# A change to a kernel

A Trainium2 kernel in Tile for eight cores. Each change is traced through the code before it is run; then its result is given, and at the end why.

## The inputs

From the reference program:

~~~python
kernel_name = 'mk_adj_preln_d1_adj_r2_1bc152'
_drawn_inputs = setup_float32
def setup_float32(seed: int=0):
    np.random.seed(seed)
    _w = jnp.asarray
    def _rec_inputs():
        import jax
        import jax.numpy as jnp
        _gk = jax.random.key(0)
        x = -0.0002928 + 1 * jax.random.normal(jax.random.fold_in(_gk, 1), (4096, 256), jnp.float32)
        _w = (1.0 + jnp.arange(4096, dtype=jnp.float32)) ** (-0.5)
        _w = _w / _w.mean()
        _pij = jnp.clip(0.00195312 * _w[:, None] * _w[None, :], 0.0, 1.0)
        _a = jax.random.uniform(jax.random.fold_in(_gk, 2), (4096, 4096)) < _pij
        _a = jnp.logical_or(_a, jnp.swapaxes(_a, -1, -2))
        _a = jnp.logical_or(_a, jnp.eye(4096, dtype=bool))
        _af = _a.astype(jnp.float32)
        _af = _af * jax.random.uniform(jax.random.fold_in(_gk, 3), (4096, 4096), jnp.float32, 0.05, 5.41998)
        adj = _af
        return (x, adj)
    x, adj = _rec_inputs()
    def _L0_gnn_setup():
        import jax, jax.numpy as jnp
        import numpy as np
        N = 4096
        D = 256
        key = jax.random.key(0)
        ks = jax.random.split(key, 6)
        s = 1.0 / np.sqrt(D)
        return {'x': jax.random.normal(ks[0], (N, D), jnp.float32), 'spatial_encoding': jax.random.normal(ks[1], (N, N), jnp.float32), 'edge_encoding': jax.random.normal(ks[2], (N, N), jnp.float32), 'Wq': jax.random.normal(ks[3], (D, D), jnp.float32) * s, 'bq': jnp.zeros((D,), jnp.float32), 'Wk': jax.random.normal(ks[4], (D, D), jnp.float32) * s, 'bk': jnp.zeros((D,), jnp.float32), 'Wv': jax.random.normal(ks[5], (D, D), jnp.float32) * s, 'bv': jnp.zeros((D,), jnp.float32)}
    _L0_gnn_all = _L0_gnn_setup()
    _L0_gnn_in = {k: v for k, v in _L0_gnn_all.items() if k in ('Wq', 'bq', 'Wk', 'bk', 'Wv', 'bv')}
    del _L0_gnn_all
    return {'x': x, 'adj': adj, 'L0_gnn_Wq': _L0_gnn_in['Wq'], 'L0_gnn_bq': _L0_gnn_in['bq'], 'L0_gnn_Wk': _L0_gnn_in['Wk'], 'L0_gnn_bk': _L0_gnn_in['bk'], 'L0_gnn_Wv': _L0_gnn_in['Wv'], 'L0_gnn_bv': _L0_gnn_in['bv']}
def setup_float32(seed=0):
    import zlib
    import numpy as np
    out = dict(_drawn_inputs(seed))
    spreads = {'L0_gnn_bq': (0.0, 0.71), 'L0_gnn_bk': (0.0, 0.8), 'L0_gnn_bv': (0.0, 0.1)}
    factors = {}
    for name, (base, spread) in spreads.items():
        noise = np.random.default_rng([zlib.crc32(name.encode()), seed]).standard_normal(out[name].shape)
        drawn = base * np.exp(spread * noise) if base else spread * noise
        out[name] = jnp.asarray(drawn.astype(out[name].dtype))
    for name, factor in factors.items():
        out[name] = (out[name] * factor).astype(out[name].dtype)
    return out
def setup_inputs():
    return {k: jnp.asarray(v).astype(jnp.bfloat16) for k, v in setup_float32(0).items()}
~~~

## The kernel

This version passes the check below.

~~~python
import concourse.bass as bass
from concourse import mybir
from concourse.masks import make_identity
F32 = mybir.dt.float32
BF16 = mybir.dt.bfloat16
U32 = mybir.dt.uint32
ALU = mybir.AluOpType
ACTF = mybir.ActivationFunctionType
AX = mybir.AxisListType
ENG = mybir.EngineType
GROUPS = [list(range(8))]
def input_shard_spec():
    return {}
def kernel(tc, ins, outs):
    nc = tc.nc
    x, adj = ins["x"], ins["adj"]
    Wq, bq, Wk = ins["L0_gnn_Wq"], ins["L0_gnn_bq"], ins["L0_gnn_Wk"]
    Wv, bv = ins["L0_gnn_Wv"], ins["L0_gnn_bv"]
    out = outs[0]
    pid_sp = nc.sync.partition_id()
    pid_act = nc.scalar.partition_id()
    def after(one, other):
        tc.add_manual_dep(
            one.ins, other.ins.name,
            mybir.DependencyInfo(mybir.DependencyClass.Sync, mybir.DependencyReason.DATA), reason="dma order",
        )
    with (
        tc.tile_pool(name="const", bufs=1) as cp,
        tc.tile_pool(name="work", bufs=3) as wp,
        tc.tile_pool(name="psS", bufs=3, space=bass.MemoryType.PSUM) as psS,
        tc.tile_pool(name="psO", bufs=1, space=bass.MemoryType.PSUM) as psO,
        tc.tile_pool(name="psM", bufs=1, space=bass.MemoryType.PSUM) as psM,
        tc.manual_schedule(engines={ENG.PE, ENG.Activation, ENG.DVE, ENG.SP}),
    ):
        def big(name):
            return psS.tile([128, 1024], F32, name=name, tag="s")
        def small(name, shape=(128, 4), dt=F32):
            return psM.tile(list(shape), dt, name=name, tag="m")
        xq = cp.tile([128, 2, 2, 256], BF16, name="xq")
        xv = x[:, :].rearrange("(a r b i p) d -> b a i r (p d)", a=4, r=8, b=2, i=32, p=2)
        for b in range(2):
            eng, pid = (nc.sync, pid_sp) if b == 0 else (nc.scalar, pid_act)
            eng.dma_start(
                out=xq[:, b].rearrange("q p d -> q (p d)"),
                in_=xv[b][:, :, bass.ds(pid, 1), :].rearrange("a i r e -> a i (r e)"),
            )
        wq_sb = cp.tile([128, 2, 256], BF16, name="wq_sb")
        wk_sb = cp.tile([128, 2, 256], BF16, name="wk_sb")
        wv_sb = cp.tile([128, 2, 256], BF16, name="wv_sb")
        brow = cp.tile([1, 256], BF16, name="brow")
        bvb = cp.tile([128, 256], BF16, name="bvb")
        nc.sync.dma_start(out=wq_sb[:], in_=Wq[:, :].rearrange("(h p) d -> p h d", p=128))
        nc.sync.dma_start(out=wk_sb[:], in_=Wk[:, :].rearrange("(h p) d -> p h d", p=128))
        nc.sync.dma_start(out=brow[:], in_=bq[:].rearrange("(o d) -> o d", o=1))
        nc.sync.dma_start(out=wv_sb[:], in_=Wv[:, :].rearrange("(h p) d -> p h d", p=128))
        eps = cp.tile([128, 1], F32, name="eps")
        nc.vector.memset(eps[:], 1e-5)
        ones = cp.tile([1, 8], BF16, name="ones")
        nc.vector.memset(ones[:], 1.0)
        junk = cp.tile([128, 2], F32, name="junk")
        nc.scalar.activation(out=junk[:, 0:1], in_=eps[:], func=ACTF.Sqrt)
        ident = cp.tile([128, 128], BF16, name="ident")
        make_identity(nc, ident[:])
        identf = cp.tile([128, 128], F32, name="identf")
        make_identity(nc, identf[:])
        m2i = cp.tile([4, 4], F32, name="m2i")
        nc.gpsimd.tensor_scalar(out=m2i[:], in0=identf[0:4, 0:4], scalar1=-2.0, scalar2=None, op0=ALU.mult)
        V_own = cp.tile([128, 4, 257], BF16, name="V_own")
        nc.gpsimd.memset(V_own[:, :, 256:257], 1.0)
        adj_sb = [cp.tile([128, 4, 1024], BF16, name=f"adj{m}") for m in range(4)]
        av = adj[:, :].rearrange("(t r b j p) (a k) -> b p t a j r k", t=4, r=8, b=2, j=32, p=2, a=4)
        def load_adj(m, t):
            return nc.sync.dma_start(
                out=adj_sb[m][:, t, :],
                in_=av[m // 2, m % 2, t][:, :, bass.ds(pid_sp, 1), :].rearrange("a j r k -> a j (r k)"),
            )
        for t in range(4):
            load_adj(0, t)
        nc.sync.dma_start(out=bvb[:], in_=bv[:].rearrange("(o d) -> o d", o=1).to_broadcast([128, 256]))
        A = cp.tile([128, 2, 256], BF16, name="A")
        aps = big("aps")
        for mh in range(2):
            for kh in range(2):
                nc.tensor.matmul(
                    aps[:, 256 * mh : 256 * mh + 256], lhsT=wq_sb[:, kh, 128 * mh : 128 * mh + 128],
                    rhs=wk_sb[:, kh, :], start=(kh == 0), stop=(kh == 1),
                )
        hT_own = cp.tile([128, 2, 2, 128, 2], BF16, name="hT_own")
        sts, mvs, sds, rss, hns = [], [], [], [], []
        for m in range(4):
            sts.append(wp.tile([128, 6], F32, name="st", tag="st", bufs=4))
            mvs.append(wp.tile([128, 2], F32, name="mv", tag="mv", bufs=4))
            sds.append(wp.tile([128, 1], F32, name="sd", tag="sd", bufs=4))
            rss.append(wp.tile([128, 1], F32, name="rs", tag="rs", bufs=4))
            hns.append(wp.tile([128, 256], BF16, name="hn", tag="hn", bufs=4))
        def ln_stats(m):
            nc.vector.bn_stats(out=sts[m][:], in_=xq[:, m // 2, m % 2, :])
            nc.vector.bn_aggr(out=mvs[m][:], in_=sts[m][:])
            nc.scalar.activation(out=sds[m][:], in_=mvs[m][:, 1:2], func=ACTF.Sqrt, bias=eps[:], scale=1.0)
        def ln_scale(m):
            nc.vector.reciprocal(out=rss[m][:], in_=sds[m][:])
            nc.vector.tensor_scalar(
                out=hns[m][:], in0=xq[:, m // 2, m % 2, :], scalar1=mvs[m][:, 0:1], scalar2=rss[m][:],
                op0=ALU.subtract, op1=ALU.mult,
            )
        def ln_flip(m):
            hps = psS.tile([128, 2, 128], BF16, name="hps", tag="s")
            for dh in range(2):
                nc.tensor.transpose(hps[:, dh, :], hns[m][:, 128 * dh : 128 * dh + 128], ident[:])
            return nc.scalar.activation(out=hT_own[:, m // 2, :, :, m % 2], in_=hps[:], func=ACTF.Relu)
        ln_stats(0)
        ln_stats(1)
        nc.scalar.copy(out=A[:].rearrange("d h e -> d (h e)"), in_=aps[:, 0:512])
        bps = small("bps")
        for h in range(2):
            nc.tensor.matmul(
                bps[:, h : h + 1], lhsT=brow[:, 128 * h : 128 * h + 128], rhs=ones[:, 0:1], start=True, stop=True
            )
        ln_scale(0)
        ln_stats(2)
        ln_scale(1)
        ln_flip(0)
        ln_stats(3)
        ln_scale(2)
        ln_flip(1)
        bqc = cp.tile([128, 2], BF16, name="bqc")
        ln_scale(3)
        nc.vector.tensor_copy(out=bqc[:], in_=bps[:, 0:2])
        ln_flip(2)
        bp = cp.tile([128, 2], F32, name="bp")
        bps2 = small("bps2")
        last_relu = ln_flip(3)
        nc.scalar.activation(out=junk[:, 1:2], in_=sds[3][:], func=ACTF.Exp)
        for eh in range(2):
            for kh in range(2):
                nc.tensor.matmul(
                    bps2[:, eh : eh + 1], lhsT=wk_sb[:, kh, 128 * eh : 128 * eh + 128], rhs=bqc[:, kh : kh + 1],
                    start=(kh == 0), stop=(kh == 1),
                )
        nc.vector.tensor_copy(out=bp[:], in_=bps2[:, 0:2])
        qp = cp.tile([128, 2, 2, 128, 2], BF16, name="qp")
        def q_proj(b):
            qps = big("qps")
            for eh in range(2):
                for dh in range(2):
                    nc.tensor.matmul(
                        qps[:, 256 * eh : 256 * eh + 256], lhsT=A[:, dh, 128 * eh : 128 * eh + 128],
                        rhs=hT_own[:, b, dh].rearrange("d c p -> d (c p)"), start=(dh == 0), stop=(dh == 1),
                    )
            for eh in range(2):
                nc.vector.tensor_scalar(
                    out=qp[:, eh, b].rearrange("e c p -> e (c p)"), in0=qps[:, 256 * eh : 256 * eh + 256],
                    scalar1=bp[:, eh : eh + 1], scalar2=1.0 / 32.0, op0=ALU.add, op1=ALU.mult,
                )
        q_proj(0)
        wvT = cp.tile([128, 2, 256], BF16, name="wvT")
        wps = small("wps", (128, 2, 256), BF16)
        for vh in range(2):
            for dh in range(2):
                nc.tensor.transpose(
                    wps[:, dh, 128 * vh : 128 * vh + 128], wv_sb[:, vh, 128 * dh : 128 * dh + 128], ident[:]
                )
        nc.scalar.copy(out=wvT[:], in_=wps[:])
        q_proj(1)
        def v_proj(b):
            vps = psO.tile([128, 512], F32, name="vps", tag="O")
            for p in range(2):
                for dh in range(2):
                    nc.tensor.matmul(
                        vps[:, 256 * p : 256 * p + 256], lhsT=hT_own[:, b, dh, :, p], rhs=wvT[:, dh, :],
                        start=(dh == 0), stop=(dh == 1),
                    )
            nc.scalar.copy(
                out=V_own[:, 2 * b : 2 * b + 2, 0:256], in_=vps[:].rearrange("q (p v) -> q p v", p=2)
            )
        hT = cp.tile([128, 8, 2, 2, 4, 64], BF16, name="hT")
        V = cp.tile([128, 8, 4, 257], BF16, name="V")
        xb = cp.tile([128, 4, 256], F32, name="xb")
        Stile, mxs, Sbs, PTs, Os, nms, sums = {}, {}, {}, {}, {}, {}, {}
        def qk_half(m, t, b):
            bq_, pq = m // 2, m % 2
            if (m, t) not in Stile:
                Stile[m, t] = big("S")
                Sbs[m, t] = wp.tile([128, 1024], F32, name="sb", tag="sb", bufs=9)
            if (m, b) not in mxs:
                mxs[m, b] = wp.tile([128, 4], F32, name=f"mx{b}", tag=f"mx{b}")
            S = Stile[m, t]
            for dh in range(2):
                for a in range(4):
                    nc.tensor.matmul(
                        S[32 * a : 32 * a + 32, 512 * b : 512 * b + 512],
                        lhsT=qp[:, dh, bq_, 32 * t : 32 * t + 32, pq],
                        rhs=hT[:, :, b, dh, a, :],
                        start=(dh == 0), stop=(dh == 1), tile_position=(0, 32 * a),
                    )
        def add_half(m, t, b):
            nc.vector.tensor_tensor_reduce(
                out=Sbs[m, t][:, 512 * b : 512 * b + 512], in0=Stile[m, t][:, 512 * b : 512 * b + 512],
                in1=adj_sb[m][:, t, :].rearrange("q (r b c) -> q r b c", r=8, b=2)[:, :, b, :],
                scale=1.0, scalar=(-3.0e38 if b == 0 else mxs[m, 0][:, t : t + 1]),
                op0=ALU.add, op1=ALU.max, accum_out=mxs[m, b][:, t : t + 1],
            )
        def qk(m, t):
            qk_half(m, t, 0)
            qk_half(m, t, 1)
        def add(m, t):
            add_half(m, t, 0)
            add_half(m, t, 1)
        def mx_flip(m):
            mps = small("mps", (4, 128))
            nc.tensor.transpose(mps[:], mxs[m, 1][:], identf[:])
            mr = wp.tile([4, 4, 32], F32, name="mr", tag="mr")
            mr1 = wp.tile([4, 32], F32, name="mr1", tag="mr1")
            nc.vector.tensor_reduce(
                out=mr1[:], in_=mps[:].rearrange("t (a j) -> t j a", a=4), axis=AX.X, op=ALU.max
            )
            nc.vector.tensor_copy(out=mr[:], in_=mr1[:].unsqueeze(1).to_broadcast([4, 4, 32]))
            sums[m] = mr
        def mx_back(m):
            nps = small("nps")
            nc.tensor.matmul(nps[:], lhsT=sums[m][:].rearrange("t a j -> t (a j)"), rhs=m2i[:], start=True, stop=True)
            nms[m] = wp.tile([128, 4], F32, name="nm", tag="nm")
            nc.scalar.copy(out=nms[m][:], in_=nps[:])
        Ps = {}
        def exps(m):
            PTs[m] = cp.tile([128, 16, 4, 32], U32, name=f"PT{m}")
            for t in range(4):
                P = wp.tile([128, 1024], BF16, name="P", tag="P", bufs=5)
                Ps[m, t] = P
                nc.scalar.activation(out=P[:], in_=Sbs[m, t][:], func=ACTF.Exp, bias=nms[m][:, t : t + 1], scale=2.0)
        def flip(m, t):
            nc.vector.transpose(
                out=PTs[m][:, :, t, :], in_=Ps[m, t][:].bitcast(U32).rearrange("q (b i) -> q b i", i=32)
            )
        def values(m, ks):
            PTb = PTs[m][:].bitcast(BF16).rearrange("k b t (j p) -> k b (t j) p", p=2)
            if m not in Os:
                Os[m] = psO.tile([128, 512], F32, name="O", tag="O")
            for k in ks:
                b, r, p = k // 16, (k // 2) % 8, k % 2
                nc.tensor.matmul(
                    Os[m][:, 0:257], lhsT=PTb[:, 8 * b + r, :, p], rhs=V[:, r, 2 * b + p, :],
                    start=(k == 0), stop=(k == 31),
                )
        every = cp.tile([128, 4, 8, 256], BF16, name="every")
        ob = cp.tile([128, 4, 256], BF16, name="ob")
        def norm(m):
            ri = wp.tile([128, 1], F32, name="ri", tag="ri")
            nc.vector.reciprocal(out=ri[:], in_=Os[m][:, 256:257])
            nc.vector.scalar_tensor_tensor(
                out=ob[:, m, :], in0=Os[m][:, 0:256], scalar=ri[:], in1=xb[:, m, :], op0=ALU.mult, op1=ALU.add
            )
        with tc.collective(replica_groups=GROUPS, shared_outs=[hT[:], V[:]], sems=4) as cc:
            s = cc.sems
            n, trig = [], []
            for b in range(2):
                n.append(cc.remote_dma_broadcast_einops(
                    hT[:, :, b].rearrange("d r h a c -> d r (h a c)"),
                    hT_own[:, b].rearrange("d h c p -> d (h c p)"),
                    remote_sem=s[b], repeat="R p f -> S p R f",
                ))
                trig.append(cc.last_trigger)
            for k in range(2):
                cc.wait_inc(s[k], n[k], acquire=[hT[:, :, k]])
            for t in range(2):
                after(load_adj(1, t), last_relu)
            for t in range(3):
                qk_half(0, t, 0)
                add_half(0, t, 0)
            for b in range(2):
                v_proj(b)
                n.append(cc.remote_dma_broadcast_einops(
                    V[:, :, 2 * b : 2 * b + 2].rearrange("d r m c -> d r (m c)"),
                    V_own[:, 2 * b : 2 * b + 2].rearrange("d m c -> d (m c)"),
                    remote_sem=s[2 + b], repeat="R p f -> S p R f",
                ))
                trig.append(cc.last_trigger)
            for t in (2, 3):
                after(load_adj(1, t), trig[2])
            for k in range(2, 4):
                cc.wait_inc(s[k], n[k], acquire=[V[:, :, 2 * k - 4 : 2 * k - 2]])
            after(load_adj(2, 0), trig[3])
            for t in (1, 2, 3):
                load_adj(2, t)
            for t in range(4):
                load_adj(3, t)
        nc.gpsimd.tensor_tensor(
            out=xb[:], in0=xq[:].rearrange("q b p d -> q (b p) d"),
            in1=bvb[:].unsqueeze(1).to_broadcast([128, 4, 256]), op=ALU.add,
        )
        ov = out[:, :].rearrange("(a r b i p) d -> b p r a i d", a=4, r=8, b=2, i=32, p=2)
        with tc.collective(replica_groups=GROUPS, shared_outs=[every[:]], sems=4) as cc:
            def ship(m):
                n = cc.remote_dma_broadcast_einops(
                    every[:, m], ob[:, m, :], remote_sem=cc.sems[m], repeat="R p f -> S p R f"
                )
                cc.wait_inc(cc.sems[m], n, acquire=[every[:, m]])
                for r in range(8):
                    eng = nc.scalar if m == 3 and r % 2 else nc.sync
                    eng.dma_start(out=ov[m // 2, m % 2, r], in_=every[:, m, r])
            for t in range(3):
                qk_half(0, t, 1)
                add_half(0, t, 1)
            qk(0, 3)
            add(0, 3)
            qk(1, 0)
            add(1, 0)
            qk(1, 1)
            mx_flip(0)
            qk(1, 2)
            mx_back(0)
            exps(0)
            add(1, 1)
            add(1, 2)
            qk(1, 3)
            add(1, 3)
            flip(0, 0)
            flip(0, 1)
            qk(2, 0)
            mx_flip(1)
            qk(2, 1)
            mx_back(1)
            exps(1)
            add(2, 0)
            flip(0, 2)
            flip(0, 3)
            values(0, range(32))
            add(2, 1)
            flip(1, 0)
            qk(2, 2)
            flip(1, 1)
            add(2, 2)
            qk(2, 3)
            flip(1, 2)
            flip(1, 3)
            add(2, 3)
            values(1, range(16))
            norm(0)
            ship(0)
            mx_flip(2)
            qk(3, 0)
            add(3, 0)
            mx_back(2)
            exps(2)
            qk(3, 1)
            add(3, 1)
            values(1, range(16, 32))
            qk(3, 2)
            flip(2, 0)
            add(3, 2)
            flip(2, 1)
            qk(3, 3)
            add(3, 3)
            norm(1)
            ship(1)
            flip(2, 2)
            flip(2, 3)
            mx_flip(3)
            values(2, range(16))
            mx_back(3)
            exps(3)
            values(2, range(16, 32))
            for t in range(4):
                flip(3, t)
            norm(2)
            ship(2)
            values(3, range(32))
            norm(3)
            ship(3)
~~~

## The check

Each version is built for the chip and then run in the instruction-level simulator with its race detector on. The run must end, and the outputs must be finite and agree with the reference within bounds. A version can fail by a data race, a semaphore race, a deadlock, NaN or inf, wrong values, a read of memory that it has not written, or a refusal by the build. The simulator fills memory that was never written with NaN and refuses most reads of bytes that still belong to an earlier tile. Tile gives a tile its slot at its first write; tiles of one tag take their slots in the order in which the code first writes them, while other ready work may be reordered; a deadlock over slots is found when the kernel is built. The race detector takes semaphore waits and drains, with what follows from them, as order. Queue order serves between TensorE's matmuls and transposes, except in the row-tile case below; on another engine it does not order a compute instruction's write after an earlier compute instruction's read, whatever the distance. It also counts as data races, when nothing orders them, two engines on one PSUM bank and 32-partition quadrant, reads included; two matmuls from different row tiles of one tiling mode into one bank and quadrant; and two Pool instructions in which different Q7 cores both read or both write the same 16 partitions, the cores being counted from each operand's start partition. A wait on an engine's compute instruction covers its earlier compute instructions. Most reads of SBUF or PSUM bytes last written under another tensor's name are refused, padding included.

## Change 1, to the kernel above

~~~diff
--- before.py
+++ after.py
@@ -58,7 +58,14 @@
         ones = cp.tile([1, 8], BF16, name="ones")
         nc.vector.memset(ones[:], 1.0)
         junk = cp.tile([128, 2], F32, name="junk")
-        nc.scalar.activation(out=junk[:, 0:1], in_=eps[:], func=ACTF.Sqrt)
+        nc.scalar.activation(out=junk[:, 0:1], in_=eps[:], func=ACTF.Exp)
+        zeros = cp.tile([128, 512], BF16, name="zeros")
+        nc.vector.memset(zeros[:], 0.0)
+        warm = psO.tile([128, 512], F32, name="warm", tag="O")
+        def keep_busy(n, cols=512):
+            for _ in range(n):
+                nc.tensor.matmul(warm[:, 0:cols], lhsT=zeros[:, 0:128], rhs=zeros[:, 0:cols], start=True, stop=True)
+        keep_busy(9)
         ident = cp.tile([128, 128], BF16, name="ident")
         make_identity(nc, ident[:])
         identf = cp.tile([128, 128], F32, name="identf")
@@ -86,19 +93,21 @@
                     rhs=wk_sb[:, kh, :], start=(kh == 0), stop=(kh == 1),
                 )
         hT_own = cp.tile([128, 2, 2, 128, 2], BF16, name="hT_own")
-        sts, mvs, sds, rss, hns = [], [], [], [], []
+        sts, mvs, rss, hns = [], [], [], []
         for m in range(4):
             sts.append(wp.tile([128, 6], F32, name="st", tag="st", bufs=4))
             mvs.append(wp.tile([128, 2], F32, name="mv", tag="mv", bufs=4))
-            sds.append(wp.tile([128, 1], F32, name="sd", tag="sd", bufs=4))
             rss.append(wp.tile([128, 1], F32, name="rs", tag="rs", bufs=4))
             hns.append(wp.tile([128, 256], BF16, name="hn", tag="hn", bufs=4))
         def ln_stats(m):
             nc.vector.bn_stats(out=sts[m][:], in_=xq[:, m // 2, m % 2, :])
+        def ln_rstd(m):
             nc.vector.bn_aggr(out=mvs[m][:], in_=sts[m][:])
-            nc.scalar.activation(out=sds[m][:], in_=mvs[m][:, 1:2], func=ACTF.Sqrt, bias=eps[:], scale=1.0)
+        def ln_pow(m):
+            nc.gpsimd.tensor_scalar(
+                out=rss[m][:], in0=mvs[m][:, 1:2], scalar1=1e-5, scalar2=-0.5, op0=ALU.add, op1=ALU.pow
+            )
         def ln_scale(m):
-            nc.vector.reciprocal(out=rss[m][:], in_=sds[m][:])
             nc.vector.tensor_scalar(
                 out=hns[m][:], in0=xq[:, m // 2, m % 2, :], scalar1=mvs[m][:, 0:1], scalar2=rss[m][:],
                 op0=ALU.subtract, op1=ALU.mult,
@@ -108,29 +117,38 @@
             for dh in range(2):
                 nc.tensor.transpose(hps[:, dh, :], hns[m][:, 128 * dh : 128 * dh + 128], ident[:])
             return nc.scalar.activation(out=hT_own[:, m // 2, :, :, m % 2], in_=hps[:], func=ACTF.Relu)
-        ln_stats(0)
-        ln_stats(1)
-        nc.scalar.copy(out=A[:].rearrange("d h e -> d (h e)"), in_=aps[:, 0:512])
         bps = small("bps")
         for h in range(2):
             nc.tensor.matmul(
                 bps[:, h : h + 1], lhsT=brow[:, 128 * h : 128 * h + 128], rhs=ones[:, 0:1], start=True, stop=True
             )
+        bqc = cp.tile([128, 2], BF16, name="bqc")
+        bp = cp.tile([128, 2], F32, name="bp")
+        ln_stats(0)
+        ln_stats(1)
+        ln_rstd(0)
+        ln_rstd(1)
+        ln_pow(0)
+        ln_pow(1)
         ln_scale(0)
+        ln_flip(0)
+        keep_busy(1)
+        ln_scale(1)
+        ln_flip(1)
+        nc.scalar.copy(out=A[:].rearrange("d h e -> d (h e)"), in_=aps[:, 0:512])
         ln_stats(2)
-        ln_scale(1)
-        ln_flip(0)
         ln_stats(3)
+        ln_rstd(2)
+        ln_rstd(3)
+        ln_pow(2)
+        ln_pow(3)
         ln_scale(2)
-        ln_flip(1)
-        bqc = cp.tile([128, 2], BF16, name="bqc")
+        keep_busy(1)
+        ln_flip(2)
         ln_scale(3)
+        last_relu = ln_flip(3)
         nc.vector.tensor_copy(out=bqc[:], in_=bps[:, 0:2])
-        ln_flip(2)
-        bp = cp.tile([128, 2], F32, name="bp")
         bps2 = small("bps2")
-        last_relu = ln_flip(3)
-        nc.scalar.activation(out=junk[:, 1:2], in_=sds[3][:], func=ACTF.Exp)
         for eh in range(2):
             for kh in range(2):
                 nc.tensor.matmul(
@@ -162,6 +180,7 @@
                 )
         nc.scalar.copy(out=wvT[:], in_=wps[:])
         q_proj(1)
+        keep_busy(4)
         def v_proj(b):
             vps = psO.tile([128, 512], F32, name="vps", tag="O")
             for p in range(2):
@@ -177,78 +196,93 @@
         V = cp.tile([128, 8, 4, 257], BF16, name="V")
         xb = cp.tile([128, 4, 256], F32, name="xb")
         Stile, mxs, Sbs, PTs, Os, nms, sums = {}, {}, {}, {}, {}, {}, {}
-        def qk_half(m, t, b):
-            bq_, pq = m // 2, m % 2
+        def open_tile(m, t):
             if (m, t) not in Stile:
                 Stile[m, t] = big("S")
                 Sbs[m, t] = wp.tile([128, 1024], F32, name="sb", tag="sb", bufs=9)
-            if (m, b) not in mxs:
-                mxs[m, b] = wp.tile([128, 4], F32, name=f"mx{b}", tag=f"mx{b}")
-            S = Stile[m, t]
+            if m not in mxs:
+                mxs[m] = wp.tile([128, 3, 4], F32, name="mx", tag="mx")
+            return Stile[m, t]
+        def qk_bank(m, t, bank, rhs):
+            S = open_tile(m, t)
             for dh in range(2):
                 for a in range(4):
                     nc.tensor.matmul(
-                        S[32 * a : 32 * a + 32, 512 * b : 512 * b + 512],
-                        lhsT=qp[:, dh, bq_, 32 * t : 32 * t + 32, pq],
-                        rhs=hT[:, :, b, dh, a, :],
+                        S[32 * a : 32 * a + 32, 512 * bank : 512 * bank + 512],
+                        lhsT=qp[:, dh, m // 2, 32 * t : 32 * t + 32, m % 2], rhs=rhs(dh, a),
                         start=(dh == 0), stop=(dh == 1), tile_position=(0, 32 * a),
                     )
+        def qk_half(m, t, b):
+            qk_bank(m, t, b, lambda dh, a: hT[:, :, b, dh, a, :])
         def add_half(m, t, b):
             nc.vector.tensor_tensor_reduce(
-                out=Sbs[m, t][:, 512 * b : 512 * b + 512], in0=Stile[m, t][:, 512 * b : 512 * b + 512],
+                out=Sbs[m, t][:].rearrange("q (r b c) -> q r b c", r=8, b=2)[:, :, b, :],
+                in0=Stile[m, t][:, 512 * b : 512 * b + 512].rearrange("q (r c) -> q r c", r=8),
                 in1=adj_sb[m][:, t, :].rearrange("q (r b c) -> q r b c", r=8, b=2)[:, :, b, :],
-                scale=1.0, scalar=(-3.0e38 if b == 0 else mxs[m, 0][:, t : t + 1]),
-                op0=ALU.add, op1=ALU.max, accum_out=mxs[m, b][:, t : t + 1],
-            )
+                scale=1.0, scalar=-3.0e38, op0=ALU.add, op1=ALU.max, accum_out=mxs[m][:, 1 + b, t : t + 1],
+            )
+        def join_halves(m):
+            nc.vector.tensor_tensor(out=mxs[m][:, 0, :], in0=mxs[m][:, 1, :], in1=mxs[m][:, 2, :], op=ALU.max)
         def qk(m, t):
-            qk_half(m, t, 0)
-            qk_half(m, t, 1)
+            for h in range(2):
+                qk_bank(m, t, h, lambda dh, a: hT[:, 4 * h : 4 * h + 4, :, dh, a, :])
         def add(m, t):
-            add_half(m, t, 0)
-            add_half(m, t, 1)
-        def mx_flip(m):
+            nc.vector.tensor_tensor_reduce(
+                out=Sbs[m, t][:], in0=Stile[m, t][:], in1=adj_sb[m][:, t, :],
+                scale=1.0, scalar=-3.0e38, op0=ALU.add, op1=ALU.max, accum_out=mxs[m][:, 0, t : t + 1],
+            )
+        def mx_flip(m, t0=0, t1=4):
+            n = t1 - t0
             mps = small("mps", (4, 128))
-            nc.tensor.transpose(mps[:], mxs[m, 1][:], identf[:])
+            nc.tensor.transpose(mps[0:n], mxs[m][:, 0, t0:t1], identf[:])
             mr = wp.tile([4, 4, 32], F32, name="mr", tag="mr")
             mr1 = wp.tile([4, 32], F32, name="mr1", tag="mr1")
             nc.vector.tensor_reduce(
-                out=mr1[:], in_=mps[:].rearrange("t (a j) -> t j a", a=4), axis=AX.X, op=ALU.max
-            )
-            nc.vector.tensor_copy(out=mr[:], in_=mr1[:].unsqueeze(1).to_broadcast([4, 4, 32]))
-            sums[m] = mr
-        def mx_back(m):
+                out=mr1[0:n], in_=mps[0:n].rearrange("t (a j) -> t j a", a=4), axis=AX.X, op=ALU.max
+            )
+            nc.vector.tensor_copy(out=mr[0:n], in_=mr1[0:n].unsqueeze(1).to_broadcast([n, 4, 32]))
+            sums[m, t0] = mr
+        def mx_back(m, t0=0, t1=4):
+            n = t1 - t0
             nps = small("nps")
-            nc.tensor.matmul(nps[:], lhsT=sums[m][:].rearrange("t a j -> t (a j)"), rhs=m2i[:], start=True, stop=True)
-            nms[m] = wp.tile([128, 4], F32, name="nm", tag="nm")
-            nc.scalar.copy(out=nms[m][:], in_=nps[:])
-        Ps = {}
-        def exps(m):
-            PTs[m] = cp.tile([128, 16, 4, 32], U32, name=f"PT{m}")
-            for t in range(4):
+            nc.tensor.matmul(
+                nps[:, 0:n], lhsT=sums[m, t0][0:n].rearrange("t a j -> t (a j)"), rhs=m2i[0:n, 0:n],
+                start=True, stop=True,
+            )
+            nm = wp.tile([128, 4], F32, name="nm", tag="nm")
+            nc.scalar.copy(out=nm[:, 0:n], in_=nps[:, 0:n])
+            if m not in PTs:
+                PTs[m] = cp.tile([128, 16, 4, 32], U32, name=f"PT{m}")
+            for t in range(t0, t1):
                 P = wp.tile([128, 1024], BF16, name="P", tag="P", bufs=5)
                 Ps[m, t] = P
-                nc.scalar.activation(out=P[:], in_=Sbs[m, t][:], func=ACTF.Exp, bias=nms[m][:, t : t + 1], scale=2.0)
+                nc.scalar.activation(
+                    out=P[:], in_=Sbs[m, t][:], func=ACTF.Exp, bias=nm[:, t - t0 : t - t0 + 1], scale=2.0
+                )
+        Ps = {}
         def flip(m, t):
             nc.vector.transpose(
                 out=PTs[m][:, :, t, :], in_=Ps[m, t][:].bitcast(U32).rearrange("q (b i) -> q b i", i=32)
             )
-        def values(m, ks):
+        def values(m, ks, c0=0, c1=257):
             PTb = PTs[m][:].bitcast(BF16).rearrange("k b t (j p) -> k b (t j) p", p=2)
             if m not in Os:
                 Os[m] = psO.tile([128, 512], F32, name="O", tag="O")
             for k in ks:
                 b, r, p = k // 16, (k // 2) % 8, k % 2
                 nc.tensor.matmul(
-                    Os[m][:, 0:257], lhsT=PTb[:, 8 * b + r, :, p], rhs=V[:, r, 2 * b + p, :],
+                    Os[m][:, c0:c1], lhsT=PTb[:, 2 * r + b, :, p], rhs=V[:, r, 2 * b + p, c0:c1],
                     start=(k == 0), stop=(k == 31),
                 )
         every = cp.tile([128, 4, 8, 256], BF16, name="every")
         ob = cp.tile([128, 4, 256], BF16, name="ob")
-        def norm(m):
-            ri = wp.tile([128, 1], F32, name="ri", tag="ri")
-            nc.vector.reciprocal(out=ri[:], in_=Os[m][:, 256:257])
+        ri = cp.tile([128, 4], F32, name="ri")
+        def norm(m, c0=0, c1=256):
+            if c1 == 256:
+                nc.vector.reciprocal(out=ri[:, m : m + 1], in_=Os[m][:, 256:257])
             nc.vector.scalar_tensor_tensor(
-                out=ob[:, m, :], in0=Os[m][:, 0:256], scalar=ri[:], in1=xb[:, m, :], op0=ALU.mult, op1=ALU.add
+                out=ob[:, m, c0:c1], in0=Os[m][:, c0:c1], scalar=ri[:, m : m + 1], in1=xb[:, m, c0:c1],
+                op0=ALU.mult, op1=ALU.add,
             )
         with tc.collective(replica_groups=GROUPS, shared_outs=[hT[:], V[:]], sems=4) as cc:
             s = cc.sems
@@ -284,86 +318,91 @@
                 load_adj(2, t)
             for t in range(4):
                 load_adj(3, t)
-        nc.gpsimd.tensor_tensor(
+        xb_add = nc.gpsimd.tensor_tensor(
             out=xb[:], in0=xq[:].rearrange("q b p d -> q (b p) d"),
             in1=bvb[:].unsqueeze(1).to_broadcast([128, 4, 256]), op=ALU.add,
         )
-        ov = out[:, :].rearrange("(a r b i p) d -> b p r a i d", a=4, r=8, b=2, i=32, p=2)
-        with tc.collective(replica_groups=GROUPS, shared_outs=[every[:]], sems=4) as cc:
-            def ship(m):
+        after(xb_add, trig[3])
+        ov = out[:, :].rearrange("(a r b i p) d -> b p a i r d", a=4, r=8, b=2, i=32, p=2)
+        with tc.collective(replica_groups=GROUPS, shared_outs=[every[:]], sems=5) as cc:
+            sem = iter(cc.sems)
+            def ship(m, c0=0, c1=256, other=nc.sync):
+                one = next(sem)
                 n = cc.remote_dma_broadcast_einops(
-                    every[:, m], ob[:, m, :], remote_sem=cc.sems[m], repeat="R p f -> S p R f"
-                )
-                cc.wait_inc(cc.sems[m], n, acquire=[every[:, m]])
-                for r in range(8):
-                    eng = nc.scalar if m == 3 and r % 2 else nc.sync
-                    eng.dma_start(out=ov[m // 2, m % 2, r], in_=every[:, m, r])
+                    every[:, m, :, c0:c1], ob[:, m, c0:c1], remote_sem=one, repeat="R p f -> S p R f"
+                )
+                cc.wait_inc(one, n, acquire=[every[:, m, :, c0:c1]])
+                for a in range(4):
+                    (nc.sync, other)[a % 2].dma_start(
+                        out=ov[m // 2, m % 2, a][:, :, c0:c1], in_=every[32 * a : 32 * a + 32, m, :, c0:c1]
+                    )
             for t in range(3):
                 qk_half(0, t, 1)
                 add_half(0, t, 1)
-            qk(0, 3)
-            add(0, 3)
+            for b in range(2):
+                qk_half(0, 3, b)
+                add_half(0, 3, b)
+            join_halves(0)
             qk(1, 0)
             add(1, 0)
             qk(1, 1)
             mx_flip(0)
             qk(1, 2)
             mx_back(0)
-            exps(0)
             add(1, 1)
             add(1, 2)
+            flip(0, 0)
             qk(1, 3)
             add(1, 3)
-            flip(0, 0)
             flip(0, 1)
+            flip(0, 2)
             qk(2, 0)
             mx_flip(1)
+            flip(0, 3)
             qk(2, 1)
             mx_back(1)
-            exps(1)
-            add(2, 0)
-            flip(0, 2)
-            flip(0, 3)
+            qk(2, 2)
             values(0, range(32))
-            add(2, 1)
-            flip(1, 0)
-            qk(2, 2)
-            flip(1, 1)
-            add(2, 2)
+            for t in range(3):
+                add(2, t)
+            for t in range(4):
+                flip(1, t)
             qk(2, 3)
-            flip(1, 2)
-            flip(1, 3)
+            qk(3, 0)
             add(2, 3)
-            values(1, range(16))
             norm(0)
             ship(0)
+            qk(3, 1)
             mx_flip(2)
-            qk(3, 0)
+            values(1, range(16))
+            mx_back(2)
+            values(1, range(16, 32))
             add(3, 0)
-            mx_back(2)
-            exps(2)
-            qk(3, 1)
             add(3, 1)
-            values(1, range(16, 32))
+            flip(2, 0)
+            flip(2, 1)
+            mx_flip(3, 0, 2)
             qk(3, 2)
-            flip(2, 0)
-            add(3, 2)
-            flip(2, 1)
+            mx_back(3, 0, 2)
             qk(3, 3)
-            add(3, 3)
             norm(1)
             ship(1)
             flip(2, 2)
+            add(3, 2)
             flip(2, 3)
-            mx_flip(3)
-            values(2, range(16))
-            mx_back(3)
-            exps(3)
-            values(2, range(16, 32))
+            add(3, 3)
+            values(2, range(10))
+            mx_flip(3, 2, 4)
+            values(2, range(10, 20))
+            mx_back(3, 2, 4)
+            values(2, range(20, 32))
             for t in range(4):
                 flip(3, t)
             norm(2)
             ship(2)
-            values(3, range(32))
-            norm(3)
-            ship(3)
+            values(3, range(32), 128, 257)
+            norm(3, 128, 256)
+            ship(3, 128, 256, nc.scalar)
+            values(3, range(32), 0, 128)
+            norm(3, 0, 128)
+            ship(3, 0, 128, nc.scalar)
~~~

### Trace

1. Hunks in order.
   - The warm-up activation becomes Exp. New `zeros` [128,512] bf16 and `warm` (psO tag "O", one bank), plus `keep_busy(9)`.
   - LayerNorm: Sqrt and reciprocal become `ln_pow` on Pool, writing `rss`. `sds` goes. `bps`, the A copy and the flips move.
   - `keep_busy(4)` follows `q_proj(1)`.
   - Score columns change from (b r c) to (r b c). `mxs[m]` becomes [128,3,4]. `mx_flip`/`mx_back` take a t range, and the exps move into `mx_back`. `values` and `norm` take column ranges. `ri` becomes one const tile.
   - `xb_add` gets a dependency on `trig[3]`. Output DMAs go per `a`. The second collective has 5 semaphores and the main order is rewritten.

2. New names. `zeros` is memset by VectorE before the matmuls read it. `warm` is only written by PE. `junk[:,1:2]` is no longer written, and nothing reads it. `eps` is still read by the Exp activation after its memset. `sds` has no remaining reader. `rss[m]` is written by `ln_pow(m)` before `ln_scale(m)`, and `mvs[m]` by `ln_rstd(m)` before that. Every first read has a writer under the same name.

3. Is `ln_pow` legal and right? Both operands are SBUF fp32, so the ban on GpSimd touching PSUM, which the Trainium skill states in "PSUM — Partial Sum Buffer", does not bite. (var + 1e-5)^-0.5 equals the old reciprocal of sqrt. The Trainium skill does not list `pow` for Pool; the instruction form, `tensor_scalar` with immediates, already stands in `m2i`. Pool operands all start at partition 0, so the same Q7 core serves the same rows, and the two tiles are distinct. A small doubt remains on the ALU op.

4. psS in the prologue, three slots: aps 0, hps0 1, hps1 2, hps2 1, hps3 2. hps2 needs Relu 0 and hps3 needs Relu 1, and both stand before `ln_flip(2)` on the in-order Activation list. qps then takes slots 0 and 1, after the A copy and Relu 2. No cycle.

5. psM, one slot: bps, bps2, wps. bps2 needs the bqc copy, which precedes it. wps needs the bp copy, which also precedes it. psO: `warm`'s last writer is `keep_busy(4)`, ahead of `v_proj(0)`, so vps0 can take the slot; vps1 waits for the first copy, and O(0) for the second. Between warm and vps both writers are TensorE with K=128, one row tile, so queue order suffices.

6. Do the columns agree? `hT[:, 4h:4h+4, :, dh, a, :]` has shape 4×2×64 = 512, giving column r·128 + b·64 + c over two banks. adj's k is r·128 + b·64 + c as well, so the flat `add` matches. `add_half` scatters an (r c) half into `[:, :, b, :]` of Sb, the same layout. A flip block is 32 U32 = 64 bf16, so block = 2r+b. `values` now reads `2 * r + b` with `V[:, r, 2 * b + p]`: k=0 gives block 0; k=17 gives b=1, r=0, p=1, block 1, V slot 3; k=31 gives block 15, V slot 3. All match.

7. Maxima. For m=0, rows 1 and 2 get columns 0..3, then `join_halves(0)` fills row 0. For m≥1 `add` writes row 0 alone, and rows 1 and 2 are never read. The init of -3e38 in both halves is right, since the join takes the max. `mx_flip(3,0,2)` reads columns 0:2 after `add(3,1)`; `mx_flip(3,2,4)` reads columns 2:4 after `add(3,3)`. Only rows 0:n of mps, mr1 and mr are written and read. `m2i[0:n,0:n]` is -2·I of size 2, and bias column t-t0 is within 0..1.

8. psS in the main part: S(0,3) takes S(0,0)'s slot after its second half add. qk(1,0), (1,1), (1,2) take those of (0,1), (0,2), (0,3), all added. qk(1,3) needs add(1,0). qk(2,0), (2,1), (2,2) need add(1,1), (1,2), (1,3); each stands earlier. qk(2,3) and qk(3,0) need add(2,0) and add(2,1), issued in the loop just before. qk(3,1) needs add(2,2), qk(3,2) add(2,3), qk(3,3) add(3,0): all earlier.

9. P with 5 slots: P(1,1) needs flip(0,0) and P(1,3) needs flip(0,2); flips 0..3 of m=0 all precede `mx_back(1)`. P(2,0) needs flip(0,3) and P(2,3) needs flip(1,2), earlier. P(3,0) needs flip(1,3); P(3,1) needs flip(2,0), before `mx_back(3,0,2)`; P(3,3) needs flip(2,2), before `mx_back(3,2,4)`. Sb with 9 slots: (2,1) waits for exp(0,0), (3,3) for exp(1,2). mx, mr, mr1 and nm with 3 slots always reuse one whose reader is already listed.

10. Could the engine lists cross? flip(0,3) follows `mx_flip(1)`'s reductions, which wait for PE's transpose after qk(2,0); PE's `values(0)` comes after that transpose. `values(2, range(10))` needs flip(2,3), behind add(3,2), whose qk(3,2) precedes it on PE. nps of `mx_back(3,0,2)` needs flip(2,1), fed by `mx_back(2)`'s exps. psO: norm(0) precedes values(1), norm(1) values(2), norm(2) values(3). No cycle.

11. O(3) is one bank in two column groups. Columns 128:257 finish, norm reads them, then 0:128 starts with `start=True`, clearing only bits. Can PE write during VectorE's read? It is one tile and one bank, and Tile serializes two engines there. The second norm uses `ri[:,3]`, written by the first since c1==256.

12. Shipping: calls for m=0, 1, 2 and two for m=3 are five, equal to `sems=5`, each semaphore used once. The m=3 halves touch disjoint columns of `every` and `ob`. Output DMA a: [32,8,w] on both sides, partition 32a+i; four pieces cover all rows, and 128+128 all columns. `xb_add` now waits for `trig[3]`, traced earlier, and norm waits for xb. The internals of the collective helpers are not printed.

13. Space grows by about 1 KiB plus padding; the large tiles total near 175 KiB of about 208 KiB, so there is room. PSUM stays at 6+1+1 banks. The two-bank PSUM read in `add` is allowed: "Advanced Engine Details and Errata" in the Trainium skill says one instruction may read several banks.

14. No step reached a failure. The riskiest new access is PE's second group in O(3)'s bank beside norm's read, closed by Tile's ordering of accesses to one bank within a tile. `pow` on Pool and the strided collective destination leave some doubt. The forecast is a pass.

Verdict before the run: it passes the check (chance of passing: 83 in 100).

### Result

The version was refused by the build.

~~~text
AssertionError: tensor_scalar on nc.gpsimd: op0=add and op1=pow must each be one of bypass, add, subtract, mult, max, min, is_equal, is_gt, is_ge, is_le, is_lt, the Pool engine's TENSOR_SCALAR op set (neuron-cc: NCC_IXCG966 "Instruction engine check failed (Pool)"; a bit-vector op pair is a Vector-engine-only form there, NCC_IBIR766). not_equal and the bit-vector ops run on nc.vector.tensor_scalar; divide, pow, mod and abs_max on neither engine's tensor_scalar
~~~

## Trying a fix

The message refuses a `tensor_scalar` on `nc.gpsimd` with op0 add and op1 pow: Pool's listed set lacks pow, and neither Pool nor VectorE takes pow in `tensor_scalar`. The change's `ln_pow` is that call, for (variance + 1e-5) to the power -0.5 in `rss[m]`; step 3 doubted the op but let it pass. No other printed line uses `ALU.pow`, and `m2i` uses mult, which is listed. A repair has to fill `rss[m]` before `ln_scale(m)` without the removed Sqrt. Moving the call to VectorE would be refused too. ScalarE's Ln with bias `eps`, then Exp with scale -0.5, gives the same power; the Trainium skill ("ScalarE: Activation LUTs") names a table set holding both.

~~~diff
--- before.py
+++ after.py
@@ -105,7 +105,6 @@
             nc.vector.bn_aggr(out=mvs[m][:], in_=sts[m][:])
         def ln_pow(m):
-            nc.gpsimd.tensor_scalar(
-                out=rss[m][:], in0=mvs[m][:, 1:2], scalar1=1e-5, scalar2=-0.5, op0=ALU.add, op1=ALU.pow
-            )
+            nc.scalar.activation(out=rss[m][:], in_=mvs[m][:, 1:2], func=ACTF.Ln, bias=eps[:], scale=1.0)
+            nc.scalar.activation(out=rss[m][:], in_=rss[m][:], func=ACTF.Exp, scale=-0.5)
         def ln_scale(m):
             nc.vector.tensor_scalar(
~~~

No pow remains, and exp(-0.5·ln(var + 1e-5)) is the wanted factor, in fp32. Each pair enters ScalarE's fixed order after its `ln_rstd` and before the Relu that needs it, so no cycle arises; the in-place Exp is ordered by Tile after Ln. No tile is added. The remaining risk is a fault the refusal hid, such as the strided collective destination or the reuse of the bank of O(3); a pass is likelier. Chance of passing: 84 in 100.

The patched version passed the check.

The run confirms that with pow gone the build accepts the kernel, and that the Ln and Exp pair keeps the outputs within bounds; the patched version was not run on a chip. The try's "without the removed Sqrt" is too strong: the message refuses neither `ACTF.Sqrt` nor `nc.vector.reciprocal`, and the kernel before the change passed with them. The patch cures the fault for the check and adds no dependency by hand; the pairs only take places in ScalarE's fixed order, so Relu 0 now stands behind the pair of `ln_pow(1)`. It gives up one part of the change: the factor is made on ScalarE again, not on Pool. No other printed line needs the mend.

## Why change 1 failed

Each of `op0` and `op1` must belong to the op set of the engine that runs the `tensor_scalar`, and one op outside it is enough for a refusal. The rule comes from the message, and it decides at the first traced call, `ln_pow(0)`, before any slot, semaphore or value matters. Before the change an `ACTF.Sqrt` activation and `nc.vector.reciprocal` made the factor, so no `tensor_scalar` carried a power.

On a chip. The build refuses this version, so no program exists and nothing reaches a chip.

The trace in hindsight. Step 3 went wrong. It stopped at the right line and asked whether `ln_pow` is legal, but rested on "the instruction form, `tensor_scalar` with immediates, already stands in `m2i`". That line carries `op0=ALU.mult` alone, so it vouches for `mult` on Pool and says nothing of `pow`. The form was checked, and the op was left as "A small doubt".

The printed code held a hint, not proof: before the change no printed instruction used `ALU.pow`. Step 14 named the Pool `pow` only as a leftover doubt and gave the riskiest place to O(3)'s bank, although an unsupported op fails on every schedule.

Step 9's slot counts stand: in the ring of five, P(3,1) reuses the slot of P(2,0), and in the ring of nine, Sb (3,3), tile 15 counted from 0, reuses the slot of tile 6, which is (1,2). The patched version leaves both rings alone.

To carry over. When a change adds a `tensor_scalar`, moves one to another engine or alters its ops, check each of `op0` and `op1` against the op set of that engine's instruction; an earlier use of the same form with another op does not vouch for the new one. By the message, `pow` is in neither the Pool nor the Vector engine's `tensor_scalar`; the patched version gets the same power from an Ln and an Exp on ScalarE.
